# A change to a kernel

A Trainium2 kernel in raw Bass. Each change is traced through the code before it is run; then its result is given, and at the end why.

## The inputs

From the reference program:

~~~python
kernel_name = 'mk_prb_d2_jaxref_r8_e7b4b1'
~~~

The reference program's inputs, by name, type and shape:

~~~text
L0_attn_x: float32 [4, 1024, 128]
L0_attn_ln1_w: float32 [128]
L0_attn_ln1_b: float32 [128]
L0_attn_Wqk: float32 [32, 128]
L0_attn_bqk: float32 [32]
L0_attn_Wv: float32 [256, 128]
L0_attn_bv: float32 [256]
L0_attn_Wg: float32 [256, 128]
L0_attn_bg: float32 [256]
L0_attn_Wo: float32 [128, 256]
L0_attn_bo: float32 [128]
L0_attn_ln2_w: float32 [128]
L0_attn_ln2_b: float32 [128]
L0_attn_gamma: float32 [4, 32]
L0_attn_beta: float32 [4, 32]
L0_attn_pos_emb: float32 [65]
L0_ffn_centroids: float32 [64, 128]
L0_ffn_expert_biases: float32 [64]
L0_ffn_Ws_up: float32 [128, 64]
L0_ffn_Ws_down: float32 [64, 128]
L0_ffn_W_up: float32 [64, 128, 64]
L0_ffn_W_down: float32 [64, 64, 128]
L1_attn_Wv: float32 [128, 128]
L1_attn_bv: float32 [128]
L1_attn_Wo: float32 [128, 128]
L1_attn_bo: float32 [128]
L1_ffn_gate_w: float32 [8, 128]
L1_ffn_gate_b: float32 [8]
L1_ffn_w0: float32 [8, 256, 128]
L1_ffn_b0: float32 [8, 256]
L1_ffn_w1: float32 [8, 256, 128]
L1_ffn_b1: float32 [8, 256]
L1_ffn_w2: float32 [8, 128, 256]
L1_ffn_b2: float32 [8, 128]
~~~

## The kernel

This version passes the check below. Parts that the changes do not touch are left out, as marked.

~~~python
from contextlib import ExitStack
import numpy as np
import concourse.bass as bass
from concourse import mybir
ALU = mybir.AluOpType
ACT = mybir.ActivationFunctionType
AX = mybir.AxisListType
F32 = mybir.dt.float32
R32 = mybir.dt.float32r
P = 128
EPS = 1e-5
LOWEST = -3.0e38
# ... lines 13 to 33 left out
def build_program(nc, a, out):
    B, N, D = a["x"].shape
    T = B * N
    SUB = T // P
    SB = N // P
    TB = 512
# ... lines 40 to 46 left out
    E1 = a["gate_w"].shape[1]
    HV = a["bv0"].shape[1]
    H1 = HV // P
    U1 = 2 * E1
    HG = 4
    DK = 8
    NG = B * HG
# ... lines 54 to 56 left out
    MAXIMA = 2 * 4 * HG * (N // TB)
# ... lines 58 to 60 left out
    SLOTS_END = CARRY + 1
    OD_W = ("od_half0", "od_half1")
    MR = 3 * HG * DK
    AV0 = 17
    NI = N // 16
    SCALE = 1.0 / float(DK) ** 0.5
# ... lines 67 to 73 stand in the diff
        shift ex gs gt pp pf ph pl vp ve va sc exq av osb mx red neg mhi l_zero gss gstp pj w1_h
        w1_l w2_h w2_l b2_h b2_l h1 h0 bg s1 ah hf1 hi1 lo1 dn1 rec on y2s ytp2 fin route rope
        route2 x_own z_own y_own e_own
        """.split()
        sem = {n: ctx.enter_context(nc.semaphore("s_" + n)) for n in names}
        base = (nc.sbuf_base + 63) // 64 * 64
        KB = 1024
        place = {}
        def region(name, start, size):
            place[name] = [base + start, base + start + size]
        def sb(where, name, shape, dt=F32):
            at, end = place[where]
            size = 4 * int(np.prod(shape[1:]))
            size = (size + 31) // 32 * 32
            assert at + size <= end, (where, name, at + size - end)
            place[where][0] = at + size
            return nc.alloc_sbuf_tensor_at(name, shape, dt, offset=at)
        region("keep", 0, 54 * KB)
        region("ffn0_lo", 54 * KB, 33 * KB)
        region("ffn0_hi", 87 * KB, 33 * KB)
        region("gates", 120 * KB, 16 * KB)
        region("work", 136 * KB, 71 * KB + 512)
        region("attn0", 87 * KB, 33 * KB)
        region("attn0w", 120 * KB + 16 * KB, 71 * KB + 512)
        region("attn1b", 54 * KB, 48 * KB)
        region("ffn1c", 102 * KB, 2 * KB)
        region("gates1", 104 * KB, 16 * KB)
        region("v_all", 120 * KB, 16 * KB)
        region("ffn1_lo", 136 * KB, 24 * KB)
        region("attn1", 184 * KB, 23 * KB + 512)
        region("ffn1_hi", 160 * KB, 24 * KB)
# ... lines 105 to 111 stand in the diff
        IDN = sb("keep", "IDN", [P, P])
        PICK64 = sb("keep", "PICK64", [P, 64], R32)
        PICK8 = sb("keep", "PICK8", [16, 8], R32)
        COLS = sb("keep", "COLS", [P, 16])
        COL1 = sb("keep", "COL1", [P, 2 + 2 * U1])
        ST = sb("keep", "ST", [P, SB, 6])
        MV = sb("keep", "MV", [P, SB, 2])
        VE = sb("keep", "VE", [P, SB])
        SD = sb("keep", "SD", [P, SB])
# ... lines 121 to 123 left out
        WUL = sb("ffn0_lo", "WUL", [P, E0 * 64 + 64], R32)
        WDL_RAW = nc.alloc_sbuf_tensor_at("WDL_RAW", [P, UN0, D], F32, offset=place["ffn0_lo"][0])
        WDL = sb("ffn0_lo", "WDL", [P, UN0, D], R32)
        WUH = sb("ffn0_hi", "WUH", [P, E0 * 64 + 64], R32)
        WDH = sb("ffn0_hi", "WDH", [P, UN0, D], R32)
        CWT = sb("gates", "CWT", [P, T], R32)
        SU = [sb("work", f"SU{i}", [P, TB]) for i in range(2)]
        HF = [sb("work", f"HF{i}", [P, TB]) for i in range(3)]
        HH = [sb("work", f"HH{i}", [P, TB], R32) for i in range(3)]
        HL = [sb("work", f"HL{i}", [P, TB], R32) for i in range(3)]
        YF = sb("work", "YF", [P, TB])
        PICKW = sb("work", "PICKW", [P, E0, 64], R32)
        XN = sb("attn0", "XN", [P, SB, D])
        Z = sb("attn0", "Z", [P, SB, D])
        XF = sb("attn0", "XF", [P, N])
        ZF = sb("attn0", "ZF", [P, N])
        ZTH = sb("attn0", "ZTH", [P, N], R32)
        ZTL = sb("attn0", "ZTL", [P, N], R32)
# ... lines 142 to 144 left out
        WZL = sb(w, "WZL", [P, 2 * P + 2 * HV], R32)
        WZH = sb(w, "WZH", [P, 2 * P + 2 * HV], R32)
        WO0 = sb(w, "WO0", [P, H1, D])
# ... lines 148 to 151 left out
        BOB = sb(w, "BOB", [P, D])
        L2W = sb(w, "L2W", [P, D])
        L2B = sb(w, "L2B", [P, D])
# ... lines 155 to 161 left out
        CS = sb(w, "CS", [P, SB, 2 * E0], R32)
# ... lines 163 to 173 left out
        YT = sb(w, "YT", [P, SB, D])
        DIST = nc.alloc_sbuf_tensor_at("DIST", [P, GROUP, NREL], F32, offset=ROUT0)
        PROD = nc.alloc_sbuf_tensor_at("PROD", [P, GROUP, NREL], F32, offset=ROUT0 + 9 * KB)
        XN1 = sb("prep1", "XN1", [P, SB, D])
        XF1 = sb("prep1", "XF1", [P, N])
        XFP = sb("prep1", "XFP", [P, N])
# ... lines 180 to 191 stand in the diff
        CUT2 = sb("prep1", "CUT2", [P, SB, 16])
        MASK2 = sb("prep1", "MASK2", [P, SB, E1])
        SH = sb("prep1", "SH", [P, SB, E1])
        EX = sb("prep1", "EX", [P, SB, E1])
        GM = sb("prep1", "GM", [P, SB, E1])
        GSUM = sb("prep1", "GSUM", [P, 2, SB])
        GATE = sb("prep1", "GATE", [P, SB, E1])
        GS = sb("keep", "GS", [P, SUB, 2 * E1], R32)
        V1 = sb("v_all", "V1", [P, NG, SB, HG, DK])
        L = [sb("attn1b", f"L{i}", [P, HG, N], R32) for i in range(2)]
        R = [sb("attn1", f"R{i}", [P, N], R32) for i in range(2)]
        EX1 = [sb("attn1b", f"EX1{i}", [P, 2 * TB]) for i in range(4)]
        VA = [sb("attn1", f"VA{i}", [P, SB, HG, 32]) for i in range(2)]
        MX = [sb("attn1", f"MX{i}", [P, 2, HG, 4, 2]) for i in range(2)]
        MN = [sb("attn1", f"MN{i}", [P, 2, HG * 4]) for i in range(2)]
        MH = [sb("attn1", f"MH{i}", [HG * 4, P], R32) for i in range(2)]
        ML = [sb("attn1", f"ML{i}", [HG * 4, P], R32) for i in range(2)]
        OSB = [sb("attn1", f"OSB{i}", [P, TB]) for i in range(2)]
        ONE = nc.alloc_sbuf_tensor_at("ONE", [P, N], R32, offset=base + 54 * KB + 32 * KB)
        F1 = E1 * 2 * P
        W1R = nc.alloc_sbuf_tensor_at("W1R", [P, 2, F1], F32, offset=place["ffn1_lo"][0])
        W1L = sb("ffn1_lo", "W1L", [P, 2, F1], R32)
        W2R = nc.alloc_sbuf_tensor_at("W2R", [P, U1, D], F32, offset=place["ffn1_lo"][0])
        W2L = sb("ffn1_lo", "W2L", [P, U1, D], R32)
        W1H = sb("ffn1_hi", "W1H", [P, 2, F1], R32)
        W2H = sb("ffn1_hi", "W2H", [P, U1, D], R32)
        WO1 = sb("ffn1c", "WO1", [P, D])
        OT = sb("ffn1v", "OT", [P, 2 * HG, NI])
        DT = sb("ffn1x", "DT", [P, 2 * HG, NI])
        B2R = sb("ffn1c", "B2R", [16, D])
        B2H = sb("ffn1c", "B2H", [16, D], R32)
        B2L = sb("ffn1c", "B2L", [16, D], R32)
# ... lines 224 to 226 left out
        HH1 = [sb("ffn1v", f"HH1{i}", [P, TB], R32) for i in range(3)]
        HL1 = [sb("ffn1x", f"HL1{i}", [P, TB], R32) for i in range(3)]
        GTT = sb("gates1", "GTT", [16, T], R32)
# ... lines 230 to 232 left out
        FIN = sb("ffn1x", "FIN", [P, 4, D])
        phd = nc.dram_tensor("phd", [NG * 32, N], F32)
        pld = nc.dram_tensor("pld", [NG * 32, N], F32)
        od = nc.dram_tensor("od", [NG * HG, 32, N], F32)
        md = [nc.dram_tensor(f"md{i}", [2, 2, HG, TB], F32) for i in range(2)]
        PA, PB, PC, PD = [ctx.enter_context(nc.psum_tensor(n, [P, 2 * TB], F32)) for n in ("PA", "PB", "PC", "PD")]
        def bank(i):
            t = (PA, PB, PC, PD)[i // 2]
# ... lines 241 to 266 left out
        def ready(e, name, n=0, c=0):
            e.wait_ge(sem[name], n + (c + 1))
        def dmas(e, name, n):
            e.wait_ge(sem[name], 16 * n)
# ... lines 271 to 276 left out
        consts = (
            (IDN[:], a["c_ident"]), (COLS[:], a["cols0"]), (WZR[:], a["wz"]), (CEN[:], a["centroids"]),
            (EBB[:], a["expert_biases"].partition_broadcast(P)),
            (DIST[:].rearrange("p i r -> p (i r)"), a["c_dist"]), (PEB[:], a["pos_emb"].partition_broadcast(P)),
            (COS[:], a["c_cos"]), (SIN[:], a["c_sin"]), (STAGE[:, 0:64], a["c_pick64"]),
            (STAGE[0:16, 64:72], a["c_pick8"]), (BVB[:], a["bv0"].partition_broadcast(P)),
            (BOB[:], a["bo0"].partition_broadcast(P)), (L2W[:], a["ln2_w"].partition_broadcast(P)),
            (L2B[:], a["ln2_b"].partition_broadcast(P)), (WO0[:], a["wo0"].rearrange("(h p) d -> p h d", p=P)),
            (COL1[:], a["cols1"]),
        )
        def ready_apart(e, name, n=0, c=0):
            e.wait_ge(sem[name], n + (c + 1))
            e.sem_inc(sem["passed"], 1)
        @block.sync
        def _(sp):
            sp.sem_inc(sem["ph_w"], 16)
            sp.sem_inc(sem["m_w"], 64)
            sp.sem_inc(sem["out_s"], 16)
            for name in OD_W:
                sp.sem_inc(sem[name], 16)
            for b in range(B):
                sp.dma_start(X[:, SB * b:SB * b + SB, :],
                             a["x"][b].rearrange("(s p) d -> p s d", p=P)).then_inc(sem["x_in"], 16)
                if b == 0:
                    for dst, src in consts:
                        sp.dma_start(dst, src).then_inc(sem["c_in"], 16)
            sp.dma_start(WUL_RAW[:], a["w_up"]).then_inc(sem["w_in"], 16)
            sp.dma_start(WDL_RAW[:, 0:PAIRS, :], a["w_down"].rearrange("(u p) d -> p u d", p=P)).then_inc(sem["w_in"], 16)
            sp.dma_start(WDL_RAW[0:64, PAIRS, :], a["ws_down"]).then_inc(sem["w_in"], 16)
# ... lines 306 to 316 stand in the diff
            sp.dma_start(WO1[:], a["wo1"]).then_inc(sem["w2_in"], 16)
            sp.dma_start(B2R[:], a["b2"]).then_inc(sem["w2_in"], 16)
            with sp.Fori(0, B) as b:
                ready(sp, "pl", b)
                sp.dma_start(phd[bass.ds(b * P, P), :], PH[:].bitcast(F32)).then_inc(sem["ph_w"], 16)
                sp.dma_start(pld[bass.ds(b * P, P), :], PL[:].bitcast(F32)).then_inc(sem["ph_w"], 16)
            sp.wait_ge(sem["ph_w"], 32 * B + 16)
            ready(sp, "l_zero", 0, 2)
            ready(sp, "ve", 0, B - 1)
            for par in range(2):
                for j in range(HG):
                    sp.dma_start(L[par][MR + j:MR + 2 * HG:HG, j, :].bitcast(F32), ONE[0:2, :].bitcast(F32)).then_inc(sem["lr"], 16)
            def load_lr(g, par):
                for r, (l, q) in enumerate(((phd, phd), (phd, pld), (pld, phd))):
                    sp.dma_start(R[par][HG * DK * r:HG * DK * (r + 1), :].bitcast(F32),
                                 q[bass.ds(g * 32, 32), :]).then_inc(sem["lr"], 16)
                    for j in range(HG):
                        rows = slice(HG * DK * r + DK * j, HG * DK * r + DK * j + DK)
                        sp.dma_start(L[par][rows, j, :].bitcast(F32), l[bass.ds(g * 32 + j * DK, DK), :]).then_inc(sem["lr"], 16)
            def maxima(g, half, par, slot):
                e = 2 * g + half
                counted(sp, "red", slot)
                sp.dma_start(md[half][par, 0].rearrange("j (c q) -> (j c) q", q=P), MH[half][:].bitcast(F32)).then_inc(sem["m_w"], 16)
                sp.dma_start(md[half][par, 1].rearrange("j (c q) -> (j c) q", q=P), ML[half][:].bitcast(F32)).then_inc(sem["m_w"], 16)
                sp.wait_ge(sem["m_w"], e * 32 + 96)
                sp.dma_start(R[par][MR:MR + 2 * HG, TB * half:TB * half + TB].bitcast(F32),
                             md[half][par].rearrange("x j q -> (x j) q")).then_inc(sem["m_r"], 16)
            def store_out(g, half):
                counted(sp, "osb", g * 2, half)
                sp.dma_start(od[bass.ds(g * HG, HG), :, TB * half:TB * half + TB].rearrange("h r q -> (h r) q"),
# ... lines 347 to 349 left out
            with sp.Fori(0, NG // 2 - 1) as i:
# ... lines 351 to 368 left out
            def load_heads(n):
                sp.wait_ge(sem["on"], n + 1)
                for t, x in ((OT, 0), (DT, DK)):
                    for h in range(2 * HG):
                        sp.dma_start(t[:, h, :], od[bass.ds(n * (2 * HG) + h, 1), x:x + DK, :].rearrange(
                            "h d (c i) -> c (h d) i", i=NI)).then_inc(sem["ot_in"], 16)
            def store_tile(n):
                counted(sp, "fin", n)
                sp.dma_start(out[bass.ds(n * TB, TB), :].rearrange("(s p) d -> p s d", p=P), FIN[:]).then_inc(sem["out_s"], 16)
            load_heads(0)
            with sp.Fori(0, NT - 1) as i:
# ... lines 380 to 382 left out
            dmas(sp, "out_s", NT + 1)
        @block.gpsimd
        def _(pool):
            for name in ("xtl", "extl", "on"):
                pool.sem_inc(sem[name], 1)
            with pool.Fori(0, B) as b:
                ready(pool, "xf", b)
                pool.tensor_copy(XTH[:, bass.ds(b * N, N)], XF[:]).then_inc(sem["xth"], 1)
                ready(pool, "xth", b)
                pool.tensor_tensor(XTL[:, bass.ds(b * N, N)], XF[:], XTH[:, bass.ds(b * N, N)], ALU.subtract).then_inc(sem["xtl"], 1)
            ready(pool, "xr", 0, B - 1)
            for c in range(WCH):
                es = slice(E0 // WCH * c, E0 // WCH * (c + 1))
                pool.tensor_copy(PICKW[:, es, :], PICK64[:, es].unsqueeze(2).to_broadcast([P, E0 // WCH, 64])
                                 ).then_inc(sem["pickw"], 1)
            counted(pool, "d_x", 0, NT - 1)
            for t, v in ((L[0], 0.0), (L[1], 0.0), (ONE, 1.0)):
                pool.memset(t[:].bitcast(F32), v).then_inc(sem["l_zero"], 1)
            with pool.Fori(0, B) as b:
                ready(pool, "exf", b)
                pool.tensor_copy(XTH[:, bass.ds(b * N, N)], XF1[:]).then_inc(sem["exth"], 1)
                ready(pool, "exth", b)
                pool.tensor_tensor(XTL[:, bass.ds(b * N, N)], XF1[:], XTH[:, bass.ds(b * N, N)], ALU.subtract).then_inc(sem["extl"], 1)
            ready(pool, "pl", 0, B - 1)
            pool.wait_ge(sem["ph_w"], 32 * B + 16)
            ready(pool, "ve", 0, B - 1)
            for t in VA:
                pool.memset(t[:], 1.0).then_inc(sem["l_zero"], 1)
            ready(pool, "l_zero", 0, 4)
            def value_columns(g, par):
                pool.wait_ge(sem["av"], g * 16 + (AV0 - 16))
# ... lines 414 to 420 stand in the diff
                ready(pool, "w1_h", 0, c)
                pool.tensor_tensor(low[:], raw[:], high[:], ALU.subtract).then_inc(sem["w1_l"], 1)
            with pool.Fori(0, NG // 2 - 1) as i:
                for par in range(2):
                    value_columns(i * 2 + (par + 1), 1 - par)
            value_columns(NG - 1, 1)
            with pool.Fori(0, NT) as n:
                ready(pool, "rec", n)
                pool.wait_ge(sem["pj"], n + 1)
                pool.tensor_tensor(ON[:], OT[:].rearrange("p h i -> p (h i)"), REC[:], ALU.mult).then_inc(sem["on"], 1)
        def norm_stats(e, pre, x_of, n):
            for s in range(SB):
                last = nc.vector.bn_stats(ST[:, s, :], x_of(s))
            last.then_inc(sem[pre + "_own"], 1)
            ready_apart(e, pre + "_own", n * 3, 0)
            for s in range(SB):
                last = nc.vector.bn_aggr(MV[:, s, :], ST[:, s, :])
            last.then_inc(sem[pre + "_own"], 1)
            ready(e, pre + "_own", n * 3, 1)
            nc.vector.tensor_scalar(VE[:], MV[:, :, 1], EPS, None, ALU.add).then_inc(sem[pre + "_var"], 1)
        def norm_apply(e, pre, x_of, out_of, done, n):
            ready(e, pre + "_std", n)
            nc.vector.reciprocal(RS[:], SD[:]).then_inc(sem[pre + "_own"], 1)
            ready(e, pre + "_own", n * 3, 2)
            for s in range(SB):
                last = nc.vector.tensor_scalar(out_of(s), x_of(s), MV[:, s, 0:1], RS[:, s:s + 1],
                                               ALU.subtract, ALU.mult)
            last.then_inc(sem[done], 1)
        def x_sub(b, s):
            return X[:, bass.ds(b * SB + s, 1), :].rearrange("p s d -> p (s d)")
        @block.vector
        def _(dve):
            for name in ("hf", "lo", "d_x", "red", "ah", "hf1", "lo1", "fin"):
                dve.sem_inc(sem[name], CREDIT)
            tt, ts, cp = nc.vector.tensor_tensor, nc.vector.tensor_scalar, nc.vector.tensor_copy
            dmas(dve, "c_in", len(consts))
            tt(PROD[:], DIST[:], PEB[:].unsqueeze(1).to_broadcast([P, GROUP, NREL]), ALU.mult).then_inc(sem["peb_m"], 1)
            cp(PICK64[:], STAGE[:, 0:64])
            cp(PICK8[:], STAGE[0:16, 64:72])
            cp(WZH[:], WZR[:]).then_inc(sem["wz_h"], 1)
            nc.vector.memset(AT[:], 0.0)
            ready(dve, "peb_m")
            nc.vector.tensor_reduce(BIAS[:], PROD[:], AX.X, ALU.add).then_inc(sem["bias_q"], 1)
            ready(dve, "wz_h")
# ... lines 465 to 477 stand in the diff
                tt(ZTL[:], ZF[:], ZTH[:], ALU.subtract).then_inc(sem["ztl"], 1)
                ready(dve, "sig", b)
                tt(BI[:], PC[:, 0:SB * E0].rearrange("p (s e) -> p s e", e=E0),
                   EBB[:].unsqueeze(1).to_broadcast([P, SB, E0]), ALU.add).then_inc(sem["bi"], 1)
                ready_apart(dve, "bi", b)
# ... lines 483 to 491 left out
                tt(CUT[:], CUT[:], BI[:], ALU.not_equal).then_inc(sem["route"], 1)
                ready(dve, "route", b * 9, 2)
                tt(SIG[:], SIG[:], CUT[:], ALU.mult).then_inc(sem["route"], 1)
                ready(dve, "route", b * 9, 3)
                nc.vector.tensor_reduce(WS[:, 0, :], SIG[:], AX.X, ALU.add).then_inc(sem["route"], 1)
                ready(dve, "route", b * 9, 4)
                ts(WS[:, 1, :], WS[:, 0, :], 1e-8, None, ALU.add).then_inc(sem["route"], 1)
# ... lines 499 to 501 left out
                tt(BI[:], SIG[:], WS[:, 2, :].unsqueeze(2).to_broadcast([P, SB, E0]), ALU.mult).then_inc(sem["route"], 1)
# ... lines 503 to 505 left out
                tt(CS[:, :, E0:2 * E0], BI[:], CS[:, :, 0:E0], ALU.subtract).then_inc(sem["cs"], 1)
                ready(dve, "qa", b)
                ts(QA[:], QA[:], COLS[:, 4:5], COLS[:, 5:6], ALU.mult, ALU.add).then_inc(sem["rope"], 1)
                ready(dve, "qb", b)
                ts(QB[:], QB[:], COLS[:, 6:7], COLS[:, 7:8], ALU.mult, ALU.add).then_inc(sem["rope"], 1)
                ready(dve, "rope", b * 4, 0)
                tt(QA[:], QA[:], COS[:], ALU.mult).then_inc(sem["rope"], 1)
                ready(dve, "rope", b * 4, 1)
                tt(QB[:], QB[:], SIN[:], ALU.mult).then_inc(sem["rope"], 1)
# ... lines 515 to 526 stand in the diff
                for h in range(2):
                    rows = slice(GROUP * h, GROUP * h + GROUP)
                    last = nc.vector.scalar_tensor_tensor(
                        out=TMP[rows, :, :], in0=PD[rows, :].rearrange("p (s i) -> p s i", i=P)[:, :, rows],
                        scalar=1.0 / GROUP, in1=BIAS[rows, :].unsqueeze(1).to_broadcast([GROUP, SB, GROUP]),
                        op0=ALU.mult, op1=ALU.add)
                last.then_inc(sem["tb"], 1)
                ready(dve, "tb", b)
                for h in range(2):
                    rows = slice(GROUP * h, GROUP * h + GROUP)
# ... lines 537 to 542 stand in the diff
                    tt(OG[:, h, :], pt[:], G[:, h, :], ALU.mult).then_inc(sem[("og0", "og1")[h]], 1)
                ready(dve, "yp", b)
                tt(YT[:], PD[:].rearrange("p (s d) -> p s d", d=D), BOB[:].unsqueeze(1).to_broadcast([P, SB, D]),
                   ALU.add).then_inc(sem["y"], 1)
                ready(dve, "y", b)
                norm_stats(dve, "y", lambda s: YT[:, s, :], b)
                norm_apply(dve, "y", lambda s: YT[:, s, :], lambda s: YT[:, s, :], "yn", b)
                ready(dve, "yn", b)
                tt(YT[:], YT[:], L2W[:].unsqueeze(1).to_broadcast([P, SB, D]), ALU.mult).then_inc(sem["yw"], 1)
                ready(dve, "yw", b)
# ... lines 553 to 558 stand in the diff
                ready(dve, "wd_h", 0, c)
                tt(WDL[:, wd_units(c), :], WDL_RAW[:, wd_units(c), :], WDH[:, wd_units(c), :],
                   ALU.subtract).then_inc(sem["wd_l"], 1)
            ready(dve, "wd_h", 0, WCH)
            tt(WDL[0:64, PAIRS, :], WDL_RAW[0:64, PAIRS, :], WDH[0:64, PAIRS, :], ALU.subtract).then_inc(sem["wd_l"], 1)
            def low_half(n, q):
# ... lines 565 to 568 left out
                tt(HL[u % 3][0:M, :], HF[u % 3][0:M, :], HH[u % 3][0:M, :], ALU.subtract).then_inc(sem["lo"], 1)
            def add_experts(n):
                ready(dve, "ytp", n)
                xs = X[:, bass.ds(n * 4, 4), :].rearrange("p s d -> p (s d)")
                tt(xs, xs, bank(6), ALU.add).then_inc(sem["d_x"], 1)
            def expert_tile(n, first):
                for p in range(UN0):
# ... lines 576 to 580 left out
                    if p < PAIRS:
                        counted(dve, "bc", n * PAIRS, p)
                        tt(HF[p % 3][:], SU[p % 2][:], bank(3 + p % 2), ALU.mult).then_inc(sem["hf"], 1)
                    else:
                        cp(HF[p % 3][0:M, :], SU[p % 2][0:M, :]).then_inc(sem["hf"], 1)
                    if p == TURN and not first:
                        add_experts(n - 1)
            expert_tile(0, True)
            with dve.Fori(0, NT - 1) as i:
                expert_tile(i + 1, False)
# ... lines 591 to 606 stand in the diff
                ready_apart(dve, "route2", b * 10, 0)
                for s in range(SB):
                    last = nc.vector.max(TOP2[:, s, :], LG[:, s, 0:14])
                last.then_inc(sem["route2"], 1)
                ready(dve, "route2", b * 10, 1)
                cp(SEL2[:, :, 0:2], TOP2[:, :, 0:2]).then_inc(sem["route2"], 1)
                tt(SH[:], LG[:, :, 0:E1], TOP2[:, :, 0:1].to_broadcast([P, SB, E1]), ALU.subtract).then_inc(sem["shift"], 1)
# ... lines 614 to 619 left out
                tt(MASK2[:], CUT2[:, :, 0:E1], LG[:, :, 0:E1], ALU.not_equal).then_inc(sem["route2"], 1)
                ready(dve, "route2", b * 10, 4)
                ready(dve, "ex", b)
                tt(GM[:], EX[:], MASK2[:], ALU.mult).then_inc(sem["route2"], 1)
                ready(dve, "route2", b * 10, 5)
                nc.vector.tensor_reduce(GSUM[:, 0, :], GM[:], AX.X, ALU.add).then_inc(sem["route2"], 1)
                ready(dve, "route2", b * 10, 6)
                nc.vector.reciprocal(GSUM[:, 1, :], GSUM[:, 0, :]).then_inc(sem["route2"], 1)
                ready(dve, "route2", b * 10, 7)
                tt(GATE[:], GM[:], GSUM[:, 1, :].unsqueeze(2).to_broadcast([P, SB, E1]), ALU.mult).then_inc(sem["route2"], 1)
                ready(dve, "route2", b * 10, 8)
                cp(GS[:, bass.ds(b * SB, SB), 0:E1], GATE[:]).then_inc(sem["route2"], 1)
# ... lines 632 to 650 stand in the diff
                gp = (par + ahead) % 2
                counted(dve, "mx", x)
                if kind == "max":
                    half, c4, j, h = u // 32, (u % 32) // 8, (u % 8) // 2, u % 2
                    nc.vector.tensor_reduce(MX[gp][:, half, j, c4, h:h + 1], mb, AX.X, ALU.max).then_inc(sem["red"], 1)
# ... lines 656 to 659 left out
                else:
                    e = (g + ahead) * 2 + u
                    dve.wait_ge(sem["m_w"], e * 32 + 32)
                    cp(MH[u][:], mb[0:HG * 4, 0:P]).then_inc(sem["mhi"], 1)
                    ready(dve, "mhi", e)
                    tt(ML[u][:], mb[0:HG * 4, 0:P], MH[u][:], ALU.subtract).then_inc(sem["red"], 1)
            for idx in range(PRO):
                slot(idx, (idx, "pro"), 0, 0)
            with dve.Fori(0, NG // 2 - 1) as i:
# ... lines 669 to 675 left out
            def low_half(n, q):
# ... lines 677 to 679 left out
                tt(HL1[u % 3][:], HF1[u % 2][:], HH1[u % 3][:], ALU.subtract).then_inc(sem["lo1"], 1)
            def finish(n):
                ready(dve, "ytp2", n)
                dve.wait_ge(sem["out_s"], n * 16 + 16)
                tt(FIN[:].rearrange("p s d -> p (s d)"), X[:, bass.ds(n * 4, 4), :].rearrange("p s d -> p (s d)"),
                   bank(6), ALU.add).then_inc(sem["fin"], 1)
            def expert_tile(n, first):
                u0 = n * U1
                for p in range(U1):
# ... lines 689 to 691 left out
                    nc.vector.scalar_tensor_tensor(
                        out=AH[p % 2][:], in0=bank(2 + p % 2), scalar=COL1[:, 2 + p:3 + p], in1=S1[p % 2][:],
                        op0=ALU.add, op1=ALU.mult).then_inc(sem["ah"], 1)
                    counted(dve, "ah", u0, p)
                    counted(dve, "bg", n * E1, p // 2)
                    counted(dve, "lo1", u0, before(p, 2, U1))
                    tt(HF1[p % 2][:], AH[p % 2][:], bank((4, 7)[p // 2 % 2]), ALU.mult).then_inc(sem["hf1"], 1)
                    if p >= 1 or not first:
                        low_half(n, p - 1)
                    if p == TURN + 1:
                        dve.wait_ge(sem["ot_in"], n * (4 * HG * 16) + 4 * HG * 16)
                        dve.wait_ge(sem["on"], n + 1)
# ... lines 704 to 707 left out
            with dve.Fori(0, NT - 1) as i:
                expert_tile(i + 1, False)
            low_half(NT, -1)
            finish(NT - 1)
        @block.scalar
        def _(act):
            for name in ("silu", "hi", "exq", "osb", "s1", "hi1", "yt", "y2s"):
# ... lines 715 to 728 stand in the diff
                fn(SIG[:].rearrange("p s e -> p (s e)"), PC[:, 0:SB * E0], ACT.Sigmoid).then_inc(sem["sig"], 1)
                ready(act, "qp", b)
                fn(QA[:], PB[:], ACT.Silu, bias=COLS[:, 2:3]).then_inc(sem["qa"], 1)
                ready(act, "qs", b)
                fn(QB[:], PC[:], ACT.Silu, bias=COLS[:, 3:4]).then_inc(sem["qb"], 1)
                ready(act, "cst", b)
                fn(CWT[:, bass.ds(b * N, N)], PA[:], copy).then_inc(sem["cwt"], 1)
# ... lines 736 to 741 stand in the diff
                ready(act, "g1p", b)
# ... lines 743 to 750 stand in the diff
            for c in range(WCH):
                fn(WUH[:, wu_cols(c)], WUL_RAW[:, wu_cols(c)], copy).then_inc(sem["wu_h"], 1)
                fn(WDH[:, wd_units(c), :], WDL_RAW[:, wd_units(c), :], copy).then_inc(sem["wd_h"], 1)
            fn(WDH[0:64, PAIRS, :], WDL_RAW[0:64, PAIRS, :], copy).then_inc(sem["wd_h"], 1)
            def high_half(n, q):
# ... lines 756 to 759 left out
                fn(HH[u % 3][0:M, :], HF[u % 3][0:M, :], copy).then_inc(sem["hi"], 1)
            def sums_out(n):
                counted(act, "down", n * UN0, UN0 - 1)
                fn(YF[:], bank(5), copy).then_inc(sem["yt"], 1)
            def expert_tile(n, first):
                for p in range(UN0):
# ... lines 766 to 770 left out
                    fn(SU[p % 2][0:M, :], bank(p % 3)[0:M, :], ACT.Silu).then_inc(sem["silu"], 1)
                    if p >= 1 or not first:
                        high_half(n, p - 1)
            expert_tile(0, True)
            with act.Fori(0, NT - 1) as i:
# ... lines 776 to 793 stand in the diff
            def exps(s, k):
                for pair in range(2):
                    counted(act, "sc", s * 2, 2 * k + pair)
                    act.wait_ge(sem["av"], s + (k - 1 + AV0))
                    fn(EX1[(2 * k + pair) % 4][:], (PA, PB)[pair][:], ACT.Exp, scale=SCALE).then_inc(sem["exq"], 1)
            def out_half(g, k):
                act.wait_ge(sem["av"], g * 16 + (k + 1 + AV0))
                act.wait_ge(sem[OD_W[k // 8]], g * 16 + 16)
                fn(OSB[k // 8][:], bank(7), copy).then_inc(sem["osb"], 1)
            dmas(act, "lr", 2 * HG + 15)
            exps(0, 0)
            with act.Fori(0, NG // 2 - 1) as i:
# ... lines 806 to 816 left out
            def high_half(n, q):
# ... lines 818 to 820 left out
                fn(HH1[u % 3][:], HF1[u % 2][:], copy).then_inc(sem["hi1"], 1)
            def sums_out(n):
                counted(act, "dn1", n * U1, U1 - 1)
                fn(Y2[:], bank(5), ACT.Identity, bias=COL1[:, 1:2]).then_inc(sem["y2s"], 1)
            def expert_tile(n, first):
                u0 = n * U1
                for p in range(U1):
# ... lines 828 to 831 left out
                    fn(S1[p % 2][:], bank(p % 2), ACT.Silu, bias=COL1[:, 2 + U1 + p:3 + U1 + p]).then_inc(sem["s1"], 1)
# ... lines 833 to 835 left out
            with act.Fori(0, NT - 1) as i:
# ... lines 837 to 840 left out
        def _(pe):
            for name in ("up", "bc", "down", "sc", "mx", "h1", "h0", "bg", "dn1"):
                pe.sem_inc(sem[name], CREDIT)
            pe.sem_inc(sem["av"], AV0)
            pe.sem_inc(sem["pj"], 1)
            mm, tr = nc.tensor.matmul, nc.tensor.transpose
            ready(pe, "wz_l")
            ready(pe, "bias_q")
            with pe.Fori(0, B) as b:
                ready(pe, "xn", b)
# ... lines 851 to 854 left out
                for s in range(SB):
                    last = mm(PC[:, E0 * s:E0 * s + E0], XF[:, P * s:P * s + P], CEN[:], start=True, stop=True)
                last.then_inc(sem["aff"], 1)
                ready(pe, "z", b)
                for s in range(SB):
                    last = tr(PB[:, P * s:P * s + P], Z[:, s, :], IDN[:])
# ... lines 861 to 874 left out
                project(PB, 0, "qp")
                ready(pe, "bi", b)
                ready(pe, "sig", b)
                project(PC, P, "qs")
# ... lines 879 to 886 left out
                project(PB, 2 * P + HV, "g0p")
                ready(pe, "qb", b)
                project(PC, 3 * P + HV, "g1p")
                dmas(pe, "c_in", len(consts))
# ... lines 891 to 896 left out
                pe.wait_ge(sem["qqd"], b * 16 + 16)
# ... lines 898 to 909 left out
                for h, (pt, g, done) in enumerate(((PB, "g0", "ot0"), (PC, "g1", "ot1"))):
# ... lines 911 to 926 left out
            ready(pe, "xr", 0, B - 1)
            pe.wait_ge(sem["xtl"], B + 1)
            ready(pe, "cwt", 0, B - 1)
# ... lines 930 to 943 left out
            def expert_tile(n, first):
                tok = bass.ds(n * TB, TB)
                xh, xl = XTH[:, tok], XTL[:, tok]
                for p in range(UN0):
                    M = P if p < PAIRS else 64
                    if first and p % (PAIRS // WCH) == 0 and p < PAIRS:
                        ready(pe, "wu_l", 0, p // (PAIRS // WCH))
                        ready(pe, "pickw", 0, p // (PAIRS // WCH))
                    if M < P:
                        dmas(pe, "c_in", len(consts))
# ... lines 954 to 968 left out
            with pe.Fori(0, NT - 1) as i:
# ... lines 970 to 974 left out
            ready(pe, "wz_l", 0, 1)
            with pe.Fori(0, B) as b:
# ... lines 977 to 981 left out
                for s in range(SB):
                    last = mm(PD[:, E1 * s:E1 * s + E1], XF1[:, P * s:P * s + P], GW[:], start=True, stop=True)
                last.then_inc(sem["lg"], 1)
                ready(pe, "xfp", b)
                for s in range(SB):
                    last = mm(PC[:, P * s:P * s + P], XFP[:, P * s:P * s + P], WV1[:], start=True, stop=True)
                last.then_inc(sem["vp"], 1)
                pe.wait_ge(sem["extl"], b + 2)
                for h in range(2):
                    t = bass.ds(b * N + TB * h, TB)
                    last = mm3(PB[:, TB * h:TB * h + TB], (WV1H[:], WV1L[:]), (XTH[:, t], XTL[:, t]), True, True)
                last.then_inc(sem["pp"], 1)
            ready(pe, "gs", 0, B - 1)
            ready(pe, "ve", 0, B - 1)
            for s in range(SUB):
                last = tr((PA, PB, PC, PD)[s // SB][0:2 * E1, P * (s % SB):P * (s % SB) + P], GS[:, s, :].bitcast(F32), IDN[:])
            last.then_inc(sem["gstp"], 1)
            ready(pe, "gt", 0, 3)
            def scores(g, k, par, pair):
                half, kc = k // 8, k % 8
                if kc == 0 and pair == 0:
                    pe.wait_ge(sem["m_r"], g * 32 + 16 * (half + 1))
                counted(pe, "exq", g * 32, 2 * (k - 1) + pair)
                for jj in range(2):
                    last = mm((PA, PB)[pair][:, TB * jj:TB * jj + TB], L[par][0:MR + 2 * HG, 2 * pair + jj, P * kc:P * kc + P],
                              R[par][0:MR + 2 * HG, TB * half:TB * half + TB], start=True, stop=True)
                last.then_inc(sem["sc"], 1)
            def products(g, k, par):
# ... lines 1010 to 1015 left out
                for j in range(HG):
# ... lines 1017 to 1019 left out
            def pslot(x, idx, g, par):
# ... lines 1021 to 1025 left out
                if kind == "max":
                    if u == 0:
                        pe.wait_ge(sem["lr"], (g + ahead) * (15 * 16) + 16 * (2 * HG + 15))
# ... lines 1029 to 1031 left out
                else:
                    ready(pe, "neg", (g + ahead) * 2 + u)
                    tr(mb[0:HG * 4, 0:P], MN[gp][:, u, :], IDN[:]).then_inc(sem["mx"], 1)
# ... lines 1035 to 1047 left out
            ready(pe, "ve", 0, B - 1)
# ... lines 1049 to 1052 left out
            with pe.Fori(0, NG // 2 - 1) as i:
                for par in range(2):
                    group(i * 2 + par, par, "body")
            group(NG - 2, 0, "body")
            group(NG - 1, 1, "end")
            ready(pe, "w1_l", 0, 2)
            counted(pe, "osb", 2 * NG - 1)
            def project_down(n, q):
# ... lines 1061 to 1066 stand in the diff
                    mm(bank(5), B2L[:], gates, start=False, stop=False)
                if q == U1 // 2:
                    ready(pe, "on", n, 1)
                    mm(bank(5), WO1[:], ON[:], start=False, stop=False).then_inc(sem["pj"], 1)
                mm3(bank(5), (W2H[:, u, :], W2L[:, u, :]), (HH1[u % 3][:], HL1[u % 3][:]),
                    False, u == U1 - 1).then_inc(sem["dn1"], 1)
            def turn_out(n):
# ... lines 1074 to 1078 left out
            def expert_tile(n, first):
                u0 = n * U1
                tok = bass.ds(n * TB, TB)
                xh, xl = XTH[:, tok], XTL[:, tok]
                for p in range(U1):
# ... lines 1084 to 1088 left out
                    if p % 2 == 0:
                        e = p // 2
                        dmas(pe, "c_in", len(consts))
                        counted(pe, "hf1", u0, 2 * e - 3)
                        mm(bank((4, 7)[e % 2]), PICK8[:, e:e + 1].to_broadcast([2 * E1, P]), GTT[:, tok],
# ... lines 1094 to 1099 left out
            with pe.Fori(0, NT - 1) as i:
# ... lines 1101 to 1104 left out
def kernel(**inputs):
# ... lines 1106 to 1109 left out
    B, N, D = x.shape
    QK, E0, E1 = f["L0_attn_Wqk"].shape[0], f["L0_ffn_W_up"].shape[0], f["L1_ffn_w0"].shape[0]
# ... lines 1112 to 1126 left out
    data = {
# ... lines 1128 to 1133 left out
        "w_up": np.concatenate([f["L0_ffn_W_up"].transpose(1, 0, 2).reshape(D, -1), f["L0_ffn_Ws_up"]], 1),
        "w_down": f["L0_ffn_W_down"].reshape(-1, D), "ws_down": f["L0_ffn_Ws_down"],
        "wv1": f["L1_attn_Wv"].T, "bv1": f["L1_attn_bv"][None], "wo1": f["L1_attn_Wo"].T,
        "gate_w": f["L1_ffn_gate_w"].T, "gate_b": f["L1_ffn_gate_b"][None],
        "w0": f["L1_ffn_w0"].transpose(2, 0, 1).reshape(D, -1), "w1": f["L1_ffn_w1"].transpose(2, 0, 1).reshape(D, -1),
        "w2": f["L1_ffn_w2"].transpose(0, 2, 1).reshape(E1 * H1, D),
# ... lines 1140 to 1147 left out
    out = nc.dram_tensor("out_x", (B * N, D), F32, kind="ExternalOutput").ap()
    build_program(nc, a, out)
    r = _run(nc, [arrays], core_ids=[0])
    return r.results[0]["out_x"].reshape(B, N, D)
~~~

## The check

Each version is built for the chip and then run in the instruction-level simulator with its race detector on. The run must end, and the outputs must be finite and agree with the reference within bounds. A version can fail by a data race, a semaphore race, a deadlock, NaN or inf, wrong values, a read of memory that it has not written, or a refusal by the build. The simulator fills memory that was never written with NaN and refuses most reads of bytes that still belong to an earlier tile.

## Change 1, to the kernel above

~~~diff
--- before.py
+++ after.py
@@ -67,7 +67,7 @@
     ctx = ExitStack()
     with ctx:
         names = """
-        passed pickw od_half0 od_half1 ot_in xfp w_in c_in x_in qqd ph_w lr m_w m_r out_s w2_in peb_m bias_q wz_h wz_l x_var x_std xn z_var
+        passed p_in pickw od_half0 od_half1 ot_in xfp w_in c_in x_in qqd ph_w lr m_w m_r out_s w2_in peb_m bias_q wz_h wz_l x_var x_std xn z_var
         z_std z xt xf xth xtl zt zf zth ztl aff sig bi cs cst cwt qp qs qa qb qr v1p v2p vb1 vb2 v1
         v2 g0p g1p g0 g1 lkt lk kvp kv st tb att ot0 ot1 og0 og1 yp y y_var y_std yn yw yb xr wu_h
         wu_l wd_h wd_l up bc silu hf hi lo down yt ytp d_x e_var e_std exn ext exf exth extl lg
@@ -105,7 +105,8 @@
         region("ffn1w", 184 * KB, 23 * KB + 512)
         region("ffn1v", 120 * KB, 16 * KB)
         region("ffn1x", 54 * KB, 48 * KB)
-        region("prep1", 160 * KB, 47 * KB + 512)
+        region("prep1", 160 * KB, 44 * KB)
+        region("prep1w", 204 * KB, 3 * KB + 512)
         X = sb("keep", "X", [P, SUB, D])
         XTH = sb("keep", "XTH", [P, T], R32)
         XTL = sb("keep", "XTL", [P, T], R32)
@@ -180,12 +181,12 @@
         PF = sb("prep1", "PF", [P, N])
         PH = sb("prep1", "PH", [P, N], R32)
         PL = sb("prep1", "PL", [P, N], R32)
-        WV1H = sb("prep1", "WV1H", [P, D], R32)
-        WV1L = sb("prep1", "WV1L", [P, D], R32)
-        WV1 = sb("prep1", "WV1", [P, D])
-        GW = sb("prep1", "GW", [P, E1])
-        GBB = sb("prep1", "GBB", [P, E1])
-        BVB1 = sb("prep1", "BVB1", [P, D])
+        WV1H = sb("prep1w", "WV1H", [P, D], R32)
+        WV1L = sb("prep1w", "WV1L", [P, D], R32)
+        WV1 = sb("prep1w", "WV1", [P, D])
+        GW = sb("prep1w", "GW", [P, E1])
+        GBB = sb("prep1w", "GBB", [P, E1])
+        BVB1 = sb("prep1w", "BVB1", [P, D])
         LG = sb("prep1", "LG", [P, SB, 16])
         TOP2 = sb("prep1", "TOP2", [P, SB, 8])
         SEL2 = sb("prep1", "SEL2", [P, SB, 8])
@@ -306,11 +307,12 @@
             with sp.Fori(0, B) as b:
                 ready(sp, "qr", b)
                 sp.dma_start(QQ[64:96, :], QA[0:32, :]).then_inc(sem["qqd"], 16)
+            ready(sp, "xr", 0, B - 1)
+            sp.dma_start(WV1[:], a["wv1"]).then_inc(sem["p_in"], 16)
+            sp.dma_start(GW[:], a["gate_w"]).then_inc(sem["p_in"], 16)
+            sp.dma_start(GBB[:], a["gate_b"].partition_broadcast(P)).then_inc(sem["p_in"], 16)
+            sp.dma_start(BVB1[:], a["bv1"].partition_broadcast(P)).then_inc(sem["p_in"], 16)
             counted(sp, "d_x", 0, NT - 1)
-            sp.dma_start(WV1[:], a["wv1"]).then_inc(sem["w2_in"], 16)
-            sp.dma_start(GW[:], a["gate_w"]).then_inc(sem["w2_in"], 16)
-            sp.dma_start(GBB[:], a["gate_b"].partition_broadcast(P)).then_inc(sem["w2_in"], 16)
-            sp.dma_start(BVB1[:], a["bv1"].partition_broadcast(P)).then_inc(sem["w2_in"], 16)
             sp.dma_start(W1R[:, 0, :], a["w1"]).then_inc(sem["w2_in"], 16)
             sp.dma_start(W1R[:, 1, :], a["w0"]).then_inc(sem["w2_in"], 16)
             sp.dma_start(W2R[:], a["w2"].rearrange("(u p) d -> p u d", p=P)).then_inc(sem["w2_in"], 16)
@@ -414,7 +416,7 @@
                 pool.tensor_copy(VA[par][:, :, :, 0:DK],
                                  V1[:, bass.ds(g, 1), :, :, :].rearrange("p g s j d -> p (g s) j d")).then_inc(sem["va"], 1)
             value_columns(0, 0)
-            dmas(pool, "w2_in", 9)
+            dmas(pool, "w2_in", 5)
             for raw, high, low in ((W1R, W1H, W1L), (W2R, W2H, W2L), (B2R, B2H, B2L)):
                 pool.tensor_copy(high[:], raw[:]).then_inc(sem["w1_h"], 1)
             for c, (raw, high, low) in enumerate(((W1R, W1H, W1L), (W2R, W2H, W2L), (B2R, B2H, B2L))):
@@ -465,13 +467,17 @@
             tt(WZL[:], WZR[:], WZH[:], ALU.subtract).then_inc(sem["wz_l"], 1)
             ready(dve, "bias_q")
             ready(dve, "wz_l")
-            with dve.Fori(0, B) as b:
+            def x_stats(b):
                 dve.wait_ge(sem["x_in"], b * 16 + 16)
                 norm_stats(dve, "x", lambda s: x_sub(b, s), b)
+            def x_apply(b):
                 norm_apply(dve, "x", lambda s: x_sub(b, s), lambda s: XN[:, s, :], "xn", b)
+            def z_stats(b):
                 ready(dve, "xn", b)
                 norm_stats(dve, "z", lambda s: XN[:, s, :], b)
+            def z_apply(b):
                 norm_apply(dve, "z", lambda s: XN[:, s, :], lambda s: Z[:, s, :], "z", b)
+            def batch(b, more):
                 ready(dve, "zt", b)
                 ts(ZF[:], PB[:], COLS[:, 0:1], COLS[:, 1:2], ALU.mult, ALU.add).then_inc(sem["zf"], 1)
                 ready(dve, "zth", b)
@@ -515,12 +521,17 @@
                 ready(dve, "rope", b * 4, 2)
                 ready(dve, "rope", b * 4, 3)
                 tt(QA[:], QA[:], QB[:], ALU.add).then_inc(sem["qr"], 1)
+                if more:
+                    x_stats(b + 1)
                 ready(dve, "v1p", b)
                 tt(V[:, 0:4, :], PD[:].rearrange("p (s e) -> p s e", e=HV),
                    BVB[:].unsqueeze(1).to_broadcast([P, 4, HV]), ALU.add).then_inc(sem["vb1"], 1)
                 ready(dve, "v2p", b)
                 tt(V[:, 4:8, :], PA[:].rearrange("p (s e) -> p s e", e=HV),
                    BVB[:].unsqueeze(1).to_broadcast([P, 4, HV]), ALU.add).then_inc(sem["vb2"], 1)
+                if more:
+                    x_apply(b + 1)
+                    z_stats(b + 1)
                 ready(dve, "lkt", b)
                 cp(LK[:], PA[:, 0:SB * 32].rearrange("p (s c) -> p s c", c=32)).then_inc(sem["lk"], 1)
                 ready(dve, "st", b)
@@ -537,6 +548,8 @@
                     last = nc.vector.scalar_tensor_tensor(out=AT[rows, :, rows], in0=TMP[rows, :, :], scalar=0.0,
                                                           in1=TMP[rows, :, :], op0=ALU.max, op1=ALU.mult)
                 last.then_inc(sem["att"], 1)
+                if more:
+                    z_apply(b + 1)
                 for h, (ot, g, pt) in enumerate((("ot0", "g0", PB), ("ot1", "g1", PC))):
                     ready(dve, ot, b)
                     ready(dve, g, b)
@@ -553,6 +566,13 @@
                 tt(YT[:], YT[:], L2B[:].unsqueeze(1).to_broadcast([P, SB, D]), ALU.add).then_inc(sem["yb"], 1)
                 ready(dve, "yb", b)
                 tt(X[:, bass.ds(b * SB, SB), :], X[:, bass.ds(b * SB, SB), :], YT[:], ALU.add).then_inc(sem["xr"], 1)
+            x_stats(0)
+            x_apply(0)
+            z_stats(0)
+            z_apply(0)
+            with dve.Fori(0, B - 1) as b:
+                batch(b, True)
+            batch(B - 1, False)
             for c in range(WCH):
                 ready(dve, "wu_h", 0, c)
                 tt(WUL[:, wu_cols(c)], WUL_RAW[:, wu_cols(c)], WUH[:, wu_cols(c)], ALU.subtract).then_inc(sem["wu_l"], 1)
@@ -591,16 +611,35 @@
             low_half(NT, -2)
             low_half(NT, -1)
             add_experts(NT - 1)
-            dmas(dve, "w2_in", 9)
+            dmas(dve, "p_in", 4)
             counted(dve, "d_x", 0, NT - 1)
             cp(WV1H[:], WV1[:]).then_inc(sem["wz_h"], 1)
             nc.vector.memset(LG[:, :, E1:16], LOWEST)
             nc.vector.memset(SEL2[:, :, 2:8], LOWEST)
             ready(dve, "wz_h", 0, 1)
             tt(WV1L[:], WV1[:], WV1H[:], ALU.subtract).then_inc(sem["wz_l"], 1)
-            with dve.Fori(0, B) as b:
+            def e_stats(b):
                 norm_stats(dve, "e", lambda s: x_sub(b, s), b)
+            def e_apply(b):
                 norm_apply(dve, "e", lambda s: x_sub(b, s), lambda s: XN1[:, s, :], "exn", b)
+            def batch2(b, more):
+                if more:
+                    e_stats(b + 1)
+                ready(dve, "pp", b)
+                dve.wait_ge(sem["ph_w"], b * 32 + 16)
+                ts(PF[:].rearrange("p (c i) -> p i c", i=NI), PB[:].rearrange("p (i c) -> p i c", i=NI),
+                   COL1[:, 0:1], None, ALU.add).then_inc(sem["pf"], 1)
+                if more:
+                    e_apply(b + 1)
+                ready(dve, "ph", b)
+                tt(PL[:], PF[:], PH[:], ALU.subtract).then_inc(sem["pl"], 1)
+                ready(dve, "vp", b)
+                for g in range(HG):
+                    x = 32 * g
+                    last = tt(V1[:, bass.ds(b * HG + g, 1), :, :, :].rearrange("p g s j d -> p (g s) (j d)"),
+                              PC[:].rearrange("p (s e) -> p s e", e=D)[:, :, x:x + 32],
+                              BVB1[:, x:x + 32].unsqueeze(1).to_broadcast([P, SB, 32]), ALU.add)
+                last.then_inc(sem["ve"], 1)
                 ready(dve, "lg", b)
                 tt(LG[:, :, 0:E1], PD[:, 0:SB * E1].rearrange("p (s e) -> p s e", e=E1),
                    GBB[:].unsqueeze(1).to_broadcast([P, SB, E1]), ALU.add).then_inc(sem["route2"], 1)
@@ -632,19 +671,11 @@
                 ready(dve, "route2", b * 10, 9)
                 tt(GS[:, bass.ds(b * SB, SB), E1:2 * E1], GATE[:], GS[:, bass.ds(b * SB, SB), 0:E1],
                    ALU.subtract).then_inc(sem["gs"], 1)
-                ready(dve, "pp", b)
-                dve.wait_ge(sem["ph_w"], b * 32 + 16)
-                ts(PF[:].rearrange("p (c i) -> p i c", i=NI), PB[:].rearrange("p (i c) -> p i c", i=NI),
-                   COL1[:, 0:1], None, ALU.add).then_inc(sem["pf"], 1)
-                ready(dve, "ph", b)
-                tt(PL[:], PF[:], PH[:], ALU.subtract).then_inc(sem["pl"], 1)
-                ready(dve, "vp", b)
-                for g in range(HG):
-                    x = 32 * g
-                    last = tt(V1[:, bass.ds(b * HG + g, 1), :, :, :].rearrange("p g s j d -> p (g s) (j d)"),
-                              PC[:].rearrange("p (s e) -> p s e", e=D)[:, :, x:x + 32],
-                              BVB1[:, x:x + 32].unsqueeze(1).to_broadcast([P, SB, 32]), ALU.add)
-                last.then_inc(sem["ve"], 1)
+            e_stats(0)
+            e_apply(0)
+            with dve.Fori(0, B - 1) as b:
+                batch2(b, True)
+            batch2(B - 1, False)
             def slot(x, idx, g, par):
                 mb = slot_bank(idx)
                 kind, u, ahead = seq_of(idx)
@@ -715,14 +746,13 @@
                 act.sem_inc(sem[name], CREDIT)
             fn, copy = nc.scalar.activation, ACT.Copy
             dmas(act, "c_in", len(consts))
-            with act.Fori(0, B) as b:
-                ready(act, "x_var", b)
-                fn(SD[:], VE[:], ACT.Sqrt).then_inc(sem["x_std"], 1)
+            def std(pre, b):
+                ready(act, pre + "_var", b)
+                fn(SD[:], VE[:], ACT.Sqrt).then_inc(sem[pre + "_std"], 1)
+            def batch(b, more):
                 ready(act, "xt", b)
                 act.wait_ge(sem["xtl"], b + 1)
                 fn(XF[:], PA[:], copy).then_inc(sem["xf"], 1)
-                ready(act, "z_var", b)
-                fn(SD[:], VE[:], ACT.Sqrt).then_inc(sem["z_std"], 1)
                 ready(act, "zf", b)
                 fn(ZTH[:], ZF[:], copy).then_inc(sem["zth"], 1)
                 ready(act, "aff", b)
@@ -736,6 +766,8 @@
                 ready(act, "vb1", b)
                 fn(V[:, 0:4, :], V[:, 0:4, :], ACT.Silu).then_inc(sem["v1"], 1)
                 ready(act, "vb2", b)
+                if more:
+                    std("x", b + 1)
                 fn(V[:, 4:8, :], V[:, 4:8, :], ACT.Silu).then_inc(sem["v2"], 1)
                 ready(act, "g0p", b)
                 fn(G[:, 0, :], PB[:], ACT.Silu, bias=COLS[:, 8:9]).then_inc(sem["g0"], 1)
@@ -743,8 +775,14 @@
                 fn(G[:, 1, :], PC[:], ACT.Silu, bias=COLS[:, 9:10]).then_inc(sem["g1"], 1)
                 ready(act, "kvp", b)
                 fn(KV[32:64, :], PA[32:64, TB:TB + HV], copy, scale=1.0 / N).then_inc(sem["kv"], 1)
-                ready(act, "y_var", b)
-                fn(SD[:], VE[:], ACT.Sqrt).then_inc(sem["y_std"], 1)
+                if more:
+                    std("z", b + 1)
+                std("y", b)
+            std("x", 0)
+            std("z", 0)
+            with act.Fori(0, B - 1) as b:
+                batch(b, True)
+            batch(B - 1, False)
             ready(act, "xr", 0, B - 1)
             act.wait_ge(sem["xtl"], B + 1)
             dmas(act, "w_in", 3)
@@ -776,18 +814,22 @@
                 expert_tile(i + 1, False)
             high_half(NT, -1)
             sums_out(NT - 1)
-            with act.Fori(0, B) as b:
-                ready(act, "e_var", b)
-                fn(SD[:], VE[:], ACT.Sqrt).then_inc(sem["e_std"], 1)
+            def batch2(b, more):
                 ready(act, "ext", b)
                 act.wait_ge(sem["extl"], b + 1)
                 fn(XF1[:], PA[:], copy).then_inc(sem["exf"], 1)
                 fn(XFP[:].rearrange("p (c i) -> p c i", i=NI), PA[:].rearrange("p (i c) -> p c i", i=NI),
                    copy).then_inc(sem["xfp"], 1)
+                if more:
+                    std("e", b + 1)
+                ready(act, "pf", b)
+                fn(PH[:], PF[:], copy).then_inc(sem["ph"], 1)
                 ready(act, "shift", b)
                 fn(EX[:], SH[:], ACT.Exp).then_inc(sem["ex"], 1)
-                ready(act, "pf", b)
-                fn(PH[:], PF[:], copy).then_inc(sem["ph"], 1)
+            std("e", 0)
+            with act.Fori(0, B - 1) as b:
+                batch2(b, True)
+            batch2(B - 1, False)
             ready(act, "gstp")
             for k, t in enumerate((PA, PB, PC, PD)):
                 fn(GTT[:, N * k:N * k + N], t[0:2 * E1, :], copy).then_inc(sem["gt"], 1)
@@ -1061,6 +1103,7 @@
                 u = q % U1
                 counted(pe, "lo1", n * U1, q)
                 if q == 0:
+                    dmas(pe, "c_in", len(consts))
                     counted(pe, "y2s", n, -1)
                     gates = GTT[:, bass.ds(n * TB, TB)]
                     mm(bank(5), B2H[:], gates, start=True, stop=False)
~~~

### Trace

1. Hunks, in order.
 - New semaphore `p_in`.
 - `prep1` shrinks to 44 KB at 160 KB, and `prep1w` takes 3.5 KB at 204 KB.
 - WV1H, WV1L, WV1, GW, GBB and BVB1 move to `prep1w`.
 - SP loads the four layer-1 weights after `xr`, counted on `p_in`.
 - Pool's `w2_in` count goes from 9 to 5.
 - DVE layer 0 is split into x/z stats/apply, with batch b+1's norms inside batch b.
 - The DVE `w2_in` wait becomes `p_in` 4.
 - DVE `batch2` runs e norms ahead and moves pf, pl and `ve` in front of the routing.
 - ACT is reordered to match, through `std`.
 - PE gets a `c_in` wait in `project_down`.

2. Shapes. PA is [P, 1024] and `fn(XF[:], PA[:], copy)` fills [P, N], so N=1024 and SB=8. `x_sub` feeds XN [P, SB, D], whose blocks are transposed with IDN, so D=128. PICK8 is [16, 8] and is indexed by e, so E1=8. `prep1w` holds 4 × 512 + 2 × 32 = 2112 bytes of 3584, so it fits. `prep1` holds XN1, XF1, XFP, PF, PH and PL, 4 KB each = 24 KB, then about 2.9 KB of routing buffers, so it fits too.

3. Early weight load. Does it land on bytes still in use at 204 KB? Layer-0 attention may own them, but SP now has `ready(sp, "xr", 0, B - 1)` first, and `xr` is the last step of the last batch. In the FFN, `work` holds 11 × 2 KB, YF 2 KB and PICKW. The sigmoid input `PC[:, 0:SB * E0]` bounds E0 by 128, hence PICKW by 32 KB, so `work` stays below 136+24+32 = 192 KB. Nothing there reaches 204 KB.

4. The other end of `prep1w`. In `attn1`, R takes 8 KB, VA 8 KB, MX 512, MN 256, MH and ML 2 KB, OSB 4 KB. OSB0 therefore spans 202.75 to 204.75 KB and OSB1 ends at 206.75 KB. OSB is written by `out_half`, which needs `av` from layer-1 products. PE reaches those only after `ready(pe, "gs", 0, B - 1)` and `ready(pe, "ve", 0, B - 1)`. All readers of the weights are finished by then, so this closes.

5. Counts. `w2_in` keeps two W1R loads, W2R, WO1 and B2R = 5, which matches Pool's 5. `p_in` has 4 DMAs and DVE waits for 64. The Trainium skill's DMA page says that only the full 16 per DMA means landed, and the waits ask for the total.

6. Layer-0 pipelining, first trip b=0. `x_stats(1)` overwrites ST, MV and VE after `z_apply(0)`, which used MV and waited for z_std; DVE has since waited for `zt`, which PE raises after its wait for `z`. ACT's `std("x", 1)` comes after its `vb2` wait, and DVE posts `vb2` before `x_apply(1)` waits for x_std. No cycle there. XN is rewritten after `v2p` of batch 0, past PE's transposes of XN. VE is rewritten by `z_stats(1)` after x_std, so ACT has read it.

7. `z_apply(1)` sits after `att`. ACT reaches `std("z", 1)` after kv, and DVE has by then given lk, vb1 and vb2. No printed wait on that path needs something DVE holds back past `z_apply`. SD is rewritten for y only after `y_var`, issued later on DVE. Last batch: `batch(B - 1, False)` skips all three, and ACT skips its two `std` calls. The sums match: x_var and x_std reach B each.

8. Layer-1 `batch2`, middle trip b. `exn(b+1)` now rises before DVE reads PD for `lg` of b. Can PE overwrite PD early? PE's lg matmul for b+1 reads XF1, made by ACT's `exf` of b+1. ACT issues that after `ready(act, "shift", b)`, and `shift` follows DVE's LG add from PD. PC likewise: `xfp` of b+1 follows `shift` of b, which follows `ve` of b on DVE. PB for b+1 needs XTH/XTL from XF1, hence the same chain. PF and PH are guarded by `dve.wait_ge(sem["ph_w"], b * 32 + 16)`. These close.

9. Same block, last trip. Before the change `ve` was the last increment of a batch, after `gs`. Now `last.then_inc(sem["ve"], 1)` comes first, and `ready(dve, "lg", b)` with the whole routing chain follows. Who relied on `ve` of B-1 to mean that the routing buffers are free? Two candidates appear: Pool's `ready(pool, "ve", 0, B - 1)` and SP's `ready(sp, "ve", 0, B - 1)`.

10. Pool first. After `ve` it fills VA at 192 to 200 KB, and `prep1` ends below 187 KB. `value_columns(0, 0)` waits for av ≥ 1, met by the initial 17. Then W1H (16 KB) and W2H (8 KB) fill 160 to 184 KB, over XN1 through PL. By `ve` and `ph_w` those are all consumed: the lg matmul precedes vp on PE, and PH and PL have been stored. That closes.

11. SP. The routing buffers start at 160+24 = 184 KB: LG 512 bytes, TOP2 256, SEL2 256, CUT2 512, MASK2, SH, EX, GM 256 each, GSUM 64, GATE 256. They span 184 to about 186.8 KB. `region("attn1", 184 * KB, ...)` begins with R[0], 4 KB, spanning 184 to 188 KB. So R[0] covers all of LG to GATE.

12. A writer of R[0] is `load_lr`: `sp.dma_start(R[par][HG * DK * r:...], q[...])`, rows 0 to 95. The last printed waits ahead of it on SP are `ph_w` 32B+16, `l_zero` index 2, and `ve` of B-1. The first `load_lr` call falls in the left-out lines. No printed SP line waits on `gs` or `route2`.

13. Does another wait imply routing is done? `l_zero` 1 to 3 come from Pool before its layer-1 loop. `ph_w` follows `pl`, which is before `ve`. PE's `gs` wait gates PE, not SP's DMA; it is a reader of R, downstream of `lr`. So nothing orders the R[0] load with the last batch's LG add, max, shift, exp, mask, gate and GS operations.

14. Timing for B-1. After `ve`, SP needs the phd/pld stores to end (about 2 µs fixed by the Trainium skill's DMA page), issues 8 ONE copies, then the R[0] copies. DVE meanwhile does some twenty small dependent operations, with an ACT Exp in the middle. The DMA writes can well land within that chain, and the accesses are unordered in any case. In the old order `ve` followed `gs` on DVE, which closed this pair.

15. PE's `c_in` wait is met long before, and `p_in` is a fresh name. Neither adds a fault.

16. Ranking: the unordered overlap of R[0] with LG/GATE in batch B-1 is the one fault found, and it exists on every schedule; a wait in the left-out SP lines is the only thing that could remove it. Wrong gates could follow, but a race detector meets the overlap first. The forecast is a data race in SBUF between SP's load of R[0] and DVE/ACT routing.

Verdict before the run: it fails with a data race (chance of passing: 10 in 100).

### Result

The version failed with a semaphore race.

~~~text
SemaphoreRace: DVE (I-8474) waits for semaphore $109 s_x_in >= 32, which can be met by SP (I-222) (incremented it to 32) and also by SP (I-224) (incremented it to 64): on hardware the wait may pass after either.
~~~

## Trying a fix

The message has DVE's wait for s_x_in >= 32 met by I-222 or I-224, both SP's. Four X loads add 16 each to the one `x_in`, so 32 comes from batches 0 and 1 and 64 includes the last. The loads stay in flight together; partial completions of later ones can fill a count of 32. The change set it off by putting `x_stats(b + 1)` right after `qr`; the old wait came after the whole batch, including `st`, likely downstream of `qqd`. A repair needs a count that no later load can fill. Per-batch semaphores would need the loop unrolled; waiting for all B loads closes every trip and keeps the pipelining. Separately, steps 11 to 14 show `ve` no longer protects R[0]'s bytes; SP must also wait for `gs`.

~~~diff
--- before.py
+++ after.py
@@ -326,4 +326,5 @@
             ready(sp, "l_zero", 0, 2)
             ready(sp, "ve", 0, B - 1)
+            ready(sp, "gs", 0, B - 1)
             for par in range(2):
                 for j in range(HG):
@@ -469,5 +470,5 @@
             ready(dve, "wz_l")
             def x_stats(b):
-                dve.wait_ge(sem["x_in"], b * 16 + 16)
+                dmas(dve, "x_in", B)
                 norm_stats(dve, "x", lambda s: x_sub(b, s), b)
             def x_apply(b):
~~~

With the wait at 16 * B, every `x_in` increment is counted, so no other can meet it. SP's `gs` wait puts the R[0] load behind the last routing operation; `gs` needs nothing that SP issues later, so no deadlock follows. No space total changes. The remaining risk is a PSUM or `w2_in` dependency in left-out lines, now that `xn` and `exn` rise earlier. The printed chains order PA to PD, so a pass is likely. Chance of passing: 77 in 100.

The patched version passed the check.

The run confirms that a wait for all 16 * B increments clears the `x_in` race; the version was not run on a chip. It orders more than needed: batch 0's statistics now wait for every X load. "A repair needs a count that no later load can fill" is too strong: issuing each load only after the earlier one's full count would serve too. "Per-batch semaphores would need the loop unrolled" is too strong: their waits could stand before the `Fori`. PE's wait on `qqd` is printed, but the lines that raise `st` and `ot0` after it are left out. No run tested the `gs` wait alone.

## Why change 1 failed

For a wait for at least a count, an increment that the wait did not count is safe when it is ordered after the wait or after the increments that the wait counted. Here batch 1's wait stood at a partial count with later X loads ordered after neither. What protected it at the head of batch 1 is likely `qqd`, issued by SP after those loads.

The Trainium skill's DMA page agrees: when DMAs in flight share a semaphore, early engine completions of a later one can fill the count, so batch 1 of X could be read stale. A chip is exposed to this; harm was not run.

The trace in hindsight. Step 6 missed the deciding line. It walked "`x_stats(1)` overwrites ST, MV and VE" but skipped the first line of `x_stats`, `dve.wait_ge(sem["x_in"], b * 16 + 16)`, and so never asked what orders the loads around that wait at its new place. Step 5 tested totals for `p_in` and `w2_in` and cited the full-count rule, yet no step applied it to `x_in`.

The second fault of steps 11 to 14, R[0] loaded over LG to GATE, was not shown by any run: the first one reported only the `x_in` race. Its byte overlap recounts correctly. Step 16's forecast that the detector meets this overlap first, as a data race, was wrong. The first R[0] load stands in left-out lines, where, as step 16 allows, a wait could remove the overlap. In the patched version SP waits for `gs` of B-1, which follows the routing, before the printed `lr` loads.

To carry over. When a wait on a semaphore shared by several DMAs in flight moves, check whether its value is the full total issued. If it is a partial count, find what made it safe at the old place and whether that still holds: the uncounted increments ordered after the wait or after the counted ones, or a proof that the counted loads were already complete.
